# A change to a kernel

A Trainium2 kernel in raw Bass. Each change is traced through the code before it is run; then its result is given, and at the end why.

## The inputs

From the reference program:

~~~python
kernel_name = 'mk_vit_tower_postln_d1_tok_img768_r4_a96de0'
~~~

The reference program's inputs, by name, type and shape:

~~~text
x: float32 [64, 3, 518, 518]
L0_tok_cls_token: float32 [1, 1, 192]
L0_tok_W: float32 [192, 6912]
L0_tok_b: float32 [192]
L0_attn_U_Q: float32 [96, 192]
L0_attn_V_Q: float32 [192, 96]
L0_attn_U_K: float32 [96, 192]
L0_attn_V_K: float32 [192, 96]
L0_attn_U_V: float32 [96, 192]
L0_attn_V_V: float32 [192, 96]
L0_attn_bias_q: float32 [192]
L0_attn_bias_k: float32 [192]
L0_attn_bias_v: float32 [192]
L0_attn_M_U: float32 [16, 64]
L0_attn_M_V: float32 [64, 16]
L0_ffn_Wr: float32 [192, 8]
L0_ffn_br: float32 [8]
L0_ffn_Wfc: float32 [8, 192, 768]
L0_ffn_bfc: float32 [8, 768]
L0_ffn_Wproj: float32 [8, 768, 192]
L0_ffn_bproj: float32 [8, 192]
~~~

## The kernel

This version passes the check below. Parts that the changes do not touch are left out, as marked.

~~~python
from contextlib import ExitStack
import numpy as np
import concourse.bass as bass
from concourse import mybir
F32 = mybir.dt.float32
I32 = mybir.dt.int32
ALU = mybir.AluOpType
ACT = mybir.ActivationFunctionType
AXX = mybir.AxisListType.X
P = 128
N = 518
HALF = N // 2
KEEP = 96
NE = KEEP // 2 + 1
U = 4 * NE
V = 2 * NE
NL = 6
LEFT = [0, 129, 130, HALF, 388, 389]
FOLD = np.arange(1, P + 1)
FOLDED = [FOLD, HALF - FOLD, HALF + FOLD, N - FOLD]
B, C, E = 64, 3, 192
IMAGES = B * C
STAGE = 48
BINS, BINSZ = 16, 2304
# ... lines 25 to 28 left out
EH = E // 2
S = BINS + 1
T = S * B
HEADS, HD, RANK, RM = 12, 16, 96, 64
HH = HEADS // 2
EXPERTS, FF = 8, 768
FC = FF // P
TILES = -(-T // P)
EPS = 1e-5
# ... lines 38 to 50 left out
def radial_rows():
# ... lines 52 to 59 left out
    at = np.arange(BINS)[:, None, None] * BINSZ + bin_doubles()[None]
# ... lines 61 to 78 left out
def dft_phase(nc, d, scratch, weight, rows, ident, spare):
    LB = IMAGES * NL // P
    PRE = 3
    XB = 4
# ... lines 83 to 88 left out
    LOW = P // XB
    MH = P // 2
    assert STAGES % 2 == 0 and PARTS < STEPS - 1 and NU * PARTS == V
    with ExitStack() as ctx:
        sb = lambda n, s: ctx.enter_context(nc.sbuf_tensor(n, s, F32))
        ps = lambda n: ctx.enter_context(nc.psum_tensor(n, [P, 512], F32))
        sem = lambda n: ctx.enter_context(nc.semaphore(n))
# ... lines 96 to 105 left out
        full = sb("full", [P, 4, U])
# ... lines 107 to 119 left out
        full_in, tables_in = sem("full_in"), sem("tables_in")
# ... lines 121 to 135 left out
        added = sem("added")
# ... lines 137 to 142 left out
        def _(sp):
# ... lines 144 to 149 left out
            def load_low(n, i):
                rows = bass.ds(n, 1) if not isinstance(n, int) else slice(n, n + 1)
                at = i * LOW
# ... lines 153 to 156 left out
            sp.dma_start(full[:], d["full"]).then_inc(full_in, 16)
# ... lines 158 to 161 left out
            sp.dma_start(ktab[:], d["ktab"]).then_inc(tables_in, 16)
            for m in range(LB):
# ... lines 164 to 170 left out
                if m < XB:
                    load_image(m, m)
                    at = m * LOW
                    sp.dma_start(low[at + NL:at + 2 * NL, 0, :], d["left"]).then_inc(tables_in, 16)
                    sp.dma_start(low[at:at + NL, 1, :], d["left"]).then_inc(tables_in, 16)
# ... lines 176 to 189 left out
            for dst, src in ((rows, "rows"), (ident, "ident")):
                sp.dma_start(dst[:], d[src]).then_inc(preloaded, 16)
            piece = JC * C * E // STEPS
            for s in range(STAGES):
                def refill(k, s=s):
                    for i in range(XB):
                        n = k * XB + (s * STAGE + i + XB)
                        done = k * XB + (s * STAGE + i + 1)
                        if not isinstance(k, int):
                            n, done = sp.snap(n), sp.snap(done)
                        one = bass.ds(n, 1) if not isinstance(n, int) else slice(n, n + 1)
                        sp.wait_ge(folded_y, done)
                        sp.dma_start(image[:, i], d["x"][one].rearrange("a p r x -> (a p) r x"))\
                            .then_inc(image_in[i], 16)
                        if i == 2:
                            group = k + (s * STEPS + 1)
                            sp.wait_ge(low_used, group if isinstance(k, int) else sp.snap(group))
# ... lines 207 to 230 left out
        def _(pe):
# ... lines 232 to 260 left out
            def leftovers(base, peeled):
# ... lines 262 to 265 left out
                for t in range(2):
                    for slot in range(XB):
                        rows = slice(slot * LOW, slot * LOW + 2 * NL)
# ... lines 269 to 293 left out
            pe.wait_ge(tables_in, 16 * (1 + 2 * XB))
# ... lines 295 to 299 left out
        def _(dve):
# ... lines 301 to 310 left out
            def fold_columns(n, j, peeled):
# ... lines 312 to 317 left out
                for k, op in ((0, ALU.add), (1, ALU.subtract)):
                    ins = nc.vector.tensor_tensor(
                        fold_x[:, i, 2 * k:2 * k + 2].rearrange("p a u -> p (a u)"), a, b, op)
                ins.then_inc(folded_x, 1)
            def combine(n, j, peeled):
# ... lines 323 to 328 left out
                nc.vector.tensor_tensor(parts[:, i, 1], a, b, ALU.add).then_inc(parts_done, 1)
# ... lines 330 to 348 left out
        def _(act):
# ... lines 350 to 356 left out
            def copy_high(n, j, peeled):
# ... lines 358 to 361 left out
                nc.scalar.copy(high[:, i], rows_ps[i][1][:, 0:2 * U]).then_inc(high_copied, 1)
            def copy_second(n, j, peeled):
# ... lines 364 to 367 left out
                src = cols_ps[j % XB][0:V, U:2 * U].rearrange("p (t v) -> p t v", t=2)
                nc.scalar.copy(second[:, i].rearrange("p (t v) -> p t v", t=2), src[:, ::-1])\
                    .then_inc(second_copied, 1)
            def square(n, j, peeled):
                i = j % 2
                act.wait_ge(parts_done, n + 1)
                if not peeled:
                    act.wait_ge(added, n - 1)
# ... lines 376 to 378 left out
            def root(n, j, half, at):
                one = slice(at, at + 1) if isinstance(at, int) else bass.ds(at, 1)
                dst = mags[0:V, half, :, :, one].rearrange("p u s a -> p s (u a)")
                nc.scalar.activation(dst, power2[:, j % 2].rearrange("p (s u) -> p s u", s=2), ACT.Sqrt)\
                    .then_inc(rooted, 1)
            def steps(base, peeled, entry=None, at=None):
                for j in range(XB):
# ... lines 386 to 388 left out
                    if not (peeled and j < 2):
                        act.wait_ge(added, base + j - 1)
# ... lines 391 to 403 left out
            act.wait_ge(added, n - 1)
# ... lines 405 to 407 left out
            act.wait_ge(added, n)
            root(n - 1, 1, (STAGES - 1) % 2, STAGE - 1)
        @block.gpsimd
        def _(pool):
            def add(n, j, peeled):
# ... lines 413 to 416 left out
                ins = nc.gpsimd.tensor_tensor(power2[:, i].rearrange("p (w v) -> p w v", w=2),
                                              squares[:, i, :, 0:V], squares[:, i, ::-1, V:U], ALU.add)
                ins.then_inc(added, 1)
# ... lines 420 to 427 left out
HS = HH * S
# ... lines 429 to 434 left out
RB = 4
def head_masks():
    f, r = np.arange(EH) // HD, np.arange(HS) // S
    of_head = (f[:, None] == np.arange(HH)).astype(np.float32)
    feat_feat = (f[:, None] == f).astype(np.float32)
    row_feat = (r[:, None] == f).astype(np.float32)
    return of_head, feat_feat, row_feat
def token_attention_phase(nc, d, scratch, weight, rows, ident, tables, h1, logits):
    with ExitStack() as ctx:
        sb = lambda n, s, t=F32: ctx.enter_context(nc.sbuf_tensor(n, s, t))
        sem = lambda n: ctx.enter_context(nc.semaphore(n))
# ... lines 446 to 451 left out
        pair_rows = sb("pair_rows", [P, E])
        tokens = sb("tokens", [EH, 2, S, B])
        down = sb("down", [EH, 3, 2, RANK])
        up = sb("up", [RANK, 3, E])
# ... lines 456 to 459 left out
        feat_feat = sb("feat_feat", [EH, EH])
        row_feat = sb("row_feat", [HS, EH])
# ... lines 462 to 470 left out
        top = sb("top", [P, GROUPS, GB // QI, HH])
        total = sb("total", [P, GROUPS, GB // QI, HH])
        probs = sb("head_probs", [P, 2, GB // QI, HH, S])
        probs_t = sb("head_probs_t", [HS, 2, GB // QI, QI, QP])
        ones = sb("ones", [EH, EH])
# ... lines 476 to 481 stand in the diff
         up_copied, qm_mm, qm_copied, k_spread, low_spread, v_mm, v_copied, score_mm, top_done, shifted,
         exp_done, summed, inverted, weights_done, turned_mm, probs_copied, out_mm, residual_done, mean_mm,
         centred, sq_done, var_mm, var_read, rooted, rstd_done, normed, logits_mm, logits_done) = [
             sem(n) for n in (
                 "weights_in tables_in zero_set pad_set ones_set mixed_in mixed_out gathers_begun parted chunk_used offset_done "
                 "pair_copied turn_mm tokens_done mixer_mm mixer_done low_mm low_qk_copied low_v_copied up_mm up_copied "
                 "qm_mm qm_copied k_spread low_spread v_mm v_copied score_mm top_done shifted exp_done summed inverted "
                 "weights_done turned_mm probs_copied out_mm residual_done mean_mm centred sq_done var_mm var_read rooted "
                 "rstd_done normed logits_mm logits_done").split()]
        value_bank = (bank[0], bank[1], bank[6])
# ... lines 492 to 498 stand in the diff
        wide = lambda a: a.rearrange("p (s b) -> p s b", b=B)
        images = lambda bg: slice(bg * GB, (bg + 1) * GB)
        of = lambda bg: slice(bg * GC, (bg + 1) * GC)
        block = ctx.enter_context(nc.Block())
        @block.sync
        def _(sp):
            for dst, src in loads:
                sp.dma_start(dst[:], d[src]).then_inc(weights_in, 16)
            sp.wait_ge(mixed_in, 16 * 2 * MIXED)
            mixed = scratch["power"][DOUBLES:].rearrange("(f p) (g s i) -> f s p g i", p=P, s=2, i=STAGE)
            for f in range(MIXED):
                for sign in range(2):
                    slot = sign * MIXED + f
                    src = gathered[:, slot // 2, slot % 2].rearrange("p (g s i) -> p s g i", s=2, i=STAGE)
                    sp.dma_start(mixed[f, sign], src[:, sign]).then_inc(mixed_out, 16)
# ... lines 514 to 521 stand in the diff
        def _(pool):
            def gather(slot, column, signal, source=scratch["power"]):
                nc.gpsimd.indirect_dma_start(
                    gathered[:, slot // 2, slot % 2], None, source,
                    bass.IndirectOffsetOnAxis(ap=rows[:, column:column + 1], axis=0)).then_inc(signal, 16)
            for f in range(2 * MIXED):
                gather(f, BINS * JP + f, mixed_in, scratch["power"][0:DOUBLES])
            pool.wait_ge(mixed_out, 16 * 2 * MIXED)
            pool.sem_inc(gathers_begun, 1)
            for p in range(PAIRS):
                for c in range(SLICES):
                    if p:
                        pool.wait_ge(parted, (p - 1) * JP + (c + 1) * SJ)
                        pool.sem_inc(gathers_begun, 1)
# ... lines 536 to 539 left out
        def _(pe):
            def multiply(p, j, acc):
                n = p * JP + j
                pe.wait_ge(parted, n + 1)
                by_channel = by_sign[:, n % RB].rearrange("p s (m c) -> p s c m", c=C)
                for k in range(2):
                    for c in range(C):
                        mm = nc.tensor.matmul(acc, by_channel[:, k, c], weight[:, 2 * j + k, c],
                                              start=j == 0 and k == 0 and c == 0,
                                              stop=j == JP - 1 and k == 1 and c == C - 1)
                mm.then_inc(chunk_used, 1)
            def turn(c):
                pe.wait_ge(pair_copied, c)
                for h in range(2):
                    mm = nc.tensor.matmul(bank[1][0:EH, h * P:(h + 1) * P], pair_rows[:, h * EH:(h + 1) * EH],
                                          ident[:], start=True, stop=True)
                mm.then_inc(turn_mm, 1)
            def low(c, first):
# ... lines 558 to 561 left out
                for x in range(3):
                    for h in range(2):
                        src = flat(tokens[:, h, 0:1]) if first else \
# ... lines 565 to 588 left out
            def pair(p, first):
                acc = bank[6 * (p % 2)][:, 0:E]
# ... lines 591 to 602 left out
            pe.wait_ge(weights_in, 16 * len(loads))
# ... lines 604 to 655 left out
            def mean(bg):
                pe.wait_ge(ones_set, 1)
# ... lines 658 to 672 left out
            def route(lo, hi):
                pe.wait_ge(normed, -(-min(hi * P, T) // GC))
                for t in range(lo, hi):
                    for h in range(2):
                        mm = nc.tensor.matmul(bank[5][:, t * EXPERTS:(t + 1) * EXPERTS],
                                              h1[:, h, t * P:(t + 1) * P], tables["w_router"][:, h],
                                              start=h == 0, stop=h == 1)
                mm.then_inc(logits_mm, 1)
            pe.wait_ge(pad_set, 2)
# ... lines 682 to 684 left out
            for g in range(GROUPS + 3):
                if g + 1 < GROUPS:
                    scores(g + 1)
                    values(g + 1)
                if g < GROUPS:
                    turned(g)
                if 1 <= g <= GROUPS:
                    weighted(g - 1)
                if g >= 3 and g % 2:
                    mean((g - 3) // 2)
                if g == GROUPS + 1:
                    pe.wait_ge(tables_in, 16 * (len(tables) + 1))
                    route(0, GC // P)
                if g >= 4 and g % 2 == 0:
                    variance((g - 4) // 2)
            for bg in range(1, NBG):
                route(bg * GC // P, (bg + 1) * GC // P if bg < NBG - 1 else TILES)
        @block.scalar
        def _(act):
            def square(bg):
# ... lines 705 to 707 left out
                for h in range(2):
                    ins = nc.scalar.activation(sq[:, h], h1[:, h, of(bg)], ACT.Square)
                ins.then_inc(sq_done, 1)
            def part(p, j):
                n = p * JP + j
                act.wait_ge(chunk_in[j], 32 * (p + 1))
                if n >= RB:
                    act.wait_ge(chunk_used, n - RB + 1)
                src = gathered[:, j].rearrange("p n (g s i) -> p s n g i", s=2, i=STAGE)
                for k in range(2):
                    ins = nc.scalar.copy(by_sign[:, n % RB, k].rearrange("p (n g i) -> p n g i", n=2, i=STAGE),
                                         src[:, k])
                ins.then_inc(parted, 1)
            def copy_rows(c):
                act.wait_ge(chunk_used, c * JP)
                if c >= 2:
                    act.wait_ge(turn_mm, c - 1)
                nc.scalar.copy(pair_rows[:], bank[6 * ((c - 1) % 2)][:, 0:E]).then_inc(pair_copied, 1)
            def copy_low(c):
# ... lines 727 to 730 left out
                nc.scalar.copy(low_qk[:, :, 0:n],
# ... lines 732 to 742 left out
            def spread_low(bg):
                if bg >= 2:
                    act.wait_ge(v_mm, (bg - 1) * (GB // 2))
                src = low_v[:, :, images(bg)].rearrange("p (o s) b -> p b o s", o=1)
                nc.scalar.copy(low_heads[:, bg % 2], src.to_broadcast([RANK, GB, HH, S]))\
# ... lines 748 to 755 left out
            for g in range(GROUPS):
# ... lines 757 to 761 left out
                nc.scalar.copy(probs_t[:, g % 2].rearrange("p c a q -> p (c a q)"), bank[3][0:HS, :])\
# ... lines 763 to 765 left out
                if g >= 4 and g % 2 == 0:
                    square((g - 4) // 2)
            square(NBG - 2)
# ... lines 769 to 772 left out
                root(bg)
            square(NBG - 1)
            root(NBG - 1)
        @block.vector
        def _(dve):
            V_ = nc.vector
            V_.memset(ones[:], 1.0 / E).then_inc(ones_set, 1)
            V_.memset(h1[:, :, T:], 0.0).then_inc(pad_set, 1)
            V_.memset(zero[:], 0.0).then_inc(zero_set, 1)
            V_.memset(qm[:, :, B * S:], 0.0).then_inc(pad_set, 1)
            by_position = lambda a: a.rearrange("p (b s) -> p s b", s=S)
            dve.wait_ge(weights_in, 16 * len(loads))
            for h in range(2):
                V_.tensor_scalar(offset[:, h, 1:S], code[:, h, 1:S], tok_bias[:, h:h + 1], None, ALU.add)
                ins = V_.tensor_scalar(offset[:, h, 0:1], code[:, h, 0:1], cls[:, h:h + 1], None, ALU.add)
            ins.then_inc(offset_done, 1)
            dve.wait_ge(mixer_mm, 1)
            V_.scalar_tensor_tensor(out=mixer[:], in0=bank[5][0:EH, 0:EH], scalar=float(HD) ** -0.5,
                                    in1=feat_feat[:], op0=ALU.mult, op1=ALU.mult).then_inc(mixer_done, 1)
            dve.wait_ge(offset_done, 1)
            V_.tensor_copy(tokens[:, :, 0, :], offset[:, :, 0:1].to_broadcast([EH, 2, B])).then_inc(tokens_done, 1)
            for c in range(PAIRS + 1):
                n = width(c)
                if c:
                    dve.wait_ge(turn_mm, c)
                    for h in range(2):
                        o = offset[:, h, at(c)].rearrange("p (s o) -> p s o", o=1).to_broadcast([EH, 2, B])
                        ins = V_.tensor_tensor(tokens[:, h, at(c)], wide(bank[1][0:EH, h * P:(h + 1) * P]), o,
                                               ALU.add)
                    ins.then_inc(tokens_done, 1)
                dve.wait_ge(low_qk_copied, c + 1)
                V_.tensor_copy(low_v[:, at(c)], wide(bank[2][0:RANK, 2 * P:2 * P + n])).then_inc(low_v_copied, 1)
# ... lines 805 to 807 left out
                for h in range(2):
                    V_.tensor_scalar(q[:, h, 0:n], bank[3][0:EH, h * P:h * P + n], bias[:, 0, h:h + 1], None,
                                     ALU.add)
                    ins = V_.tensor_scalar(k[:, h].rearrange("p b s -> p s b")[:, at(c)],
                                           wide(bank[3][0:EH, (2 + h) * P:(2 + h) * P + n]),
                                           bias[:, 1, h:h + 1], None, ALU.add)
                ins.then_inc(up_copied, 1)
                dve.wait_ge(qm_mm, c + 1)
                for h in range(2):
                    ins = V_.tensor_copy(by_position(qm[:, h, 0:B * S])[:, at(c)],
                                         wide(bank[4][0:EH, h * P:h * P + n]))
                ins.then_inc(qm_copied, 1)
            by_head = of_head[:].rearrange("p (o h q) -> p o h q", o=1, q=1).to_broadcast([EH, GB, HH, S])
            def spread_k(g):
# ... lines 822 to 825 left out
                V_.tensor_tensor(k_heads[:, g % 2], v.to_broadcast([EH, GB, HH, S]), by_head, ALU.mult)\
# ... lines 827 to 829 left out
            def less_top(g):
                dve.wait_ge(score_mm, g + 1)
                x = bank[2][:, 0:GB // QI * HS].rearrange("p (c h s) -> p c h s", c=GB // QI, h=HH)
                V_.tensor_reduce(top[:, g], x, AXX, ALU.max).then_inc(top_done, 1)
# ... lines 834 to 836 left out
                V_.tensor_tensor(probs[:, g % 2], x, along(top[:, g]), ALU.subtract).then_inc(shifted, 1)
            def weights(g):
                dve.wait_ge(exp_done, g + 1)
                V_.tensor_reduce(total[:, g], probs[:, g % 2], AXX, ALU.add).then_inc(summed, 1)
# ... lines 841 to 845 left out
            def value_rows(v):
                bg = v // 2
                for i in range(v % 2 * (GB // 4), (v % 2 + 1) * (GB // 4)):
# ... lines 849 to 853 left out
                    V_.tensor_tensor(v_heads[:, bg % 2, 2 * i:2 * i + 2].rearrange("p b h f -> p (b h) f"),
                                     value_bank[n % 3][0:HS, 0:2 * E].rearrange("p (a f) -> p a f", a=4),
                                     mask, ALU.mult).then_inc(v_copied, 1)
# ... lines 857 to 863 left out
            def centre(bg):
                dve.wait_ge(mean_mm, bg + 1)
                dve.wait_ge(residual_done, 2 * bg + 2)
                for h in range(2):
                    ins = V_.tensor_tensor(h1[:, h, of(bg)].rearrange("p (b s) -> p b s", s=S),
                                           tokens[:, h, :, images(bg)].rearrange("p s b -> p b s"),
                                           bank[7][0:EH, 0:GC].rearrange("p (b s) -> p b s", s=S), ALU.subtract)
                ins.then_inc(centred, 1)
            def variance(bg):
                dve.wait_ge(var_mm, bg + 1)
                V_.tensor_scalar(rstd[:, bg], bank[7][0:EH, 0:GC], EPS, None, ALU.add).then_inc(var_read, 1)
            def norm(bg):
# ... lines 876 to 879 left out
                for h in range(2):
                    x = h1[:, h, of(bg)]
                    ins = V_.tensor_tensor(x, x, rstd[:, bg], ALU.mult)
                ins.then_inc(normed, 1)
# ... lines 884 to 908 left out
                norm(bg)
            dve.wait_ge(logits_mm, NBG)
            V_.tensor_tensor(logits[:], bank[5][:, 0:TILES * EXPERTS].rearrange("p (t e) -> p t e", e=EXPERTS),
                             tables["b_router"][:], ALU.add).then_inc(logits_done, 1)
            dve.wait_ge(logits_done, 1)
# ... lines 914 to 919 stand in the diff
    rows = {
        "counts": np.broadcast_to(count, (TILES, EXPERTS)),
        "limits": np.broadcast_to(P * np.arange(TILES, dtype=np.float32), (EXPERTS, TILES)),
        "upto": np.tril(np.ones((EXPERTS, EXPERTS), np.float32)),
        "tile_no": np.broadcast_to(np.arange(NT, dtype=np.float32)[:, None], (NT, EXPERTS)),
    }
# ... lines 926 to 931 stand in the diff
    return {
        "w_router": [EH, 2, EXPERTS], "before": [P, P], "b_proj": [EXPERTS, E],
        "b_router": [P, TILES, EXPERTS],
        "counts": [P, TILES, EXPERTS],
        "limits": [P, EXPERTS, TILES],
# ... lines 937 to 947 stand in the diff
        sem = lambda n: ctx.enter_context(nc.semaphore(n))
        all_ones = sb("all_ones", [P, P])
# ... lines 950 to 956 stand in the diff
        ahead = sb("ahead", [P, TILES + 1, EXPERTS])
        need = sb("need", [P, EXPERTS, TILES])
        tri = sb("tri", [P, EXPERTS, EXPERTS])
        past = sb("past", [P, NT, EXPERTS])
        per_expert = sb("per_expert", [P, 3, EXPERTS])
        gate_t = sb("gate_t", [EXPERTS, TILES, P])
        stat = sb("stat", [P, 10, TILES])
        slots = sb("slots", [P, 2, TILES], I32)
        owner_f = sb("owner_f", [P, NT])
        owner = sb("owner", [P, NT], I32)
# ... lines 967 to 984 stand in the diff
        y_in = [sem(f"e_y_in{i}") for i in range(TILES // TG)]
        block = ctx.enter_context(nc.Block())
        @block.sync
        def _(sp):
            def load(j, i):
                at = bass.ds(j, 1) if not isinstance(j, int) else slice(j, j + 1)
                e = sp.value_load(owner[0:1, at], min_val=0, max_val=EXPERTS - 1)
                one = bass.ds(e, 1)
                sp.dma_start(w_fc[:, i], d["w_fc"][one].rearrange("a p h f -> (a p) h f")).then_inc(w_in[i], 16)
                sp.dma_start(b_fc[:, i], d["b_fc"][one].rearrange("a p f -> (a p) f")).then_inc(w_in[i], 16)
                sp.dma_start(w_proj[:, i], d["w_proj"][one].rearrange("a p c f -> (a p) c f"))\
                    .then_inc(w_in[i], 16)
            def load_rows(j, i):
# ... lines 998 to 1007 stand in the diff
            sp.wait_ge(scattered, 32 * TILES)
            for i in range(XT):
                load_rows(i, i)
            with sp.Fori(0, NT // XT - 1) as k:
                for i in range(XT):
                    j = sp.snap(k * XT + i)
                    done = sp.snap(j + 1)
                    following = sp.snap(j + XT)
# ... lines 1016 to 1032 stand in the diff
            for t in range(TILES):
                r = tile_rows[t]
                pool.wait_ge(rows_copied, t + 1)
# ... lines 1036 to 1051 stand in the diff
                if t >= 2:
                    pe.wait_ge(rows_copied, t - 1)
                for h in range(2):
                    mm = nc.tensor.matmul(bank[2 + t % 2][:, h * EH:(h + 1) * EH], h1[:, h, t * P:(t + 1) * P],
                                          ident[0:EH, 0:EH], start=True, stop=True)
                mm.then_inc(rows_mm, 1)
            pe.wait_ge(ones_set, 1)
# ... lines 1059 to 1064 left out
            for t in range(TILES):
                if t >= 2:
                    pe.wait_ge(turned, t - 1)
                nc.tensor.transpose(bank[4 + t % 2][0:EXPERTS, 0:P], gate[:, t], ident[:]).then_inc(turn_mm, 1)
            for t in range(TILES):
                pe.wait_ge(turned, t + 1)
                if t >= 2:
                    pe.wait_ge(based, t - 1)
                nc.tensor.matmul(bank[6 + t % 2][:, 0:E], gate_t[:, t], b_proj[:], start=True, stop=True)\
                    .then_inc(base_mm, 1)
            pe.wait_ge(based, TILES)
            def turn(j, i, q, peeled):
# ... lines 1077 to 1079 left out
                for h in range(2):
                    mm = nc.tensor.matmul(bank[q][0:EH, h * P:(h + 1) * P], slot_rows[:, i, h * EH:(h + 1) * EH],
                                          ident[:], start=True, stop=True)
# ... lines 1083 to 1095 left out
            def down(j, i, q, peeled):
                pe.wait_ge(fc_act, FC * (j + 1))
                if not peeled:
                    pe.wait_ge(proj_copied, j - 1)
                for f in range(FC):
                    mm = nc.tensor.matmul(bank[6 + q][:, 0:E], hidden[:, q, f], w_proj[:, i, f],
                                          start=f == 0, stop=f == FC - 1)
                mm.then_inc(proj_mm, 1)
# ... lines 1104 to 1109 left out
            with pe.Fori(1, NT // XT) as k:
# ... lines 1111 to 1115 left out
            up(NT - 1, XT - 1, 1, False)
            down(NT - 2, XT - 2, 0, False)
            down(NT - 1, XT - 1, 1, False)
        @block.scalar
        def _(act):
            act.wait_ge(exp_in, 1)
# ... lines 1122 to 1128 stand in the diff
                    act.wait_ge(proj_mm, j - 1)
                for f in range(FC):
                    if f % 3 == 0:
                        act.wait_ge(fc_mm, 2 * j + f // 3 + 1)
                    nc.scalar.activation(hidden[:, q, f], bank[2 + 2 * q + f // 3][:, f % 3 * P:(f % 3 + 1) * P],
                                         ACT.Gelu_apprx_tanh, bias=b_fc[:, i, f:f + 1]).then_inc(fc_act, 1)
            for i in range(XT):
                gelu(i, i, i < 2)
            with act.Fori(1, NT // XT) as k:
                for i in range(XT):
# ... lines 1139 to 1145 stand in the diff
            step = [0]
            def then(ins):
                step[0] += 1
                ins.then_inc(chain, 1)
                dve.wait_ge(chain, step[0])
            def spread(a, n, w):
                return a.rearrange("p (t o) -> p t o", o=1).to_broadcast([P, n, w])
            def repeat(a, n, w):
                return a.rearrange("p (o t) -> p o t", o=1).to_broadcast([P, n, w])
            tok = lambda a: spread(a, TILES, EXPERTS)
            V_ = nc.vector
            V_.memset(all_ones[:], 1.0).then_inc(ones_set, 1)
            then(V_.memset(ahead[:, 0], 0.0))
            then(V_.tensor_reduce(stat[:, 0], logits[:], AXX, ALU.max))
            V_.tensor_tensor(probs[:], logits[:], tok(stat[:, 0]), ALU.subtract).then_inc(exp_in, 1)
            dve.wait_ge(exp_done, 1)
            then(V_.tensor_reduce(stat[:, 1], probs[:], AXX, ALU.add))
            then(V_.reciprocal(stat[:, 1], stat[:, 1]))
            then(V_.tensor_tensor(probs[:], probs[:], tok(stat[:, 1]), ALU.mult))
            def best(src, onehot, value):
                then(V_.tensor_reduce(value, src, AXX, ALU.max))
                then(V_.tensor_tensor(far[:], src, tok(value), ALU.is_lt))
                then(V_.scalar_tensor_tensor(out=far[:], in0=far[:], scalar=float(EXPERTS), in1=counts[:],
                                             op0=ALU.mult, op1=ALU.add))
                then(V_.tensor_reduce(stat[:, 6], far[:], AXX, ALU.min))
                then(V_.tensor_tensor(onehot[:], counts[:], tok(stat[:, 6]), ALU.is_equal))
            best(probs[:], best_one, stat[:, 2])
            then(V_.scalar_tensor_tensor(out=rest[:], in0=best_one[:], scalar=-2.0, in1=probs[:],
                                         op0=ALU.mult, op1=ALU.add))
            best(rest[:], next_one, stat[:, 3])
            then(V_.tensor_tensor(rest[:], best_one[:], next_one[:], ALU.add))
            V_.tensor_tensor(picked[:], rest[:], valid[:], ALU.mult).then_inc(routed, 1)
            then(V_.tensor_tensor(stat[:, 7], stat[:, 2], stat[:, 3], ALU.add))
# ... lines 1179 to 1184 stand in the diff
            dve.wait_ge(rank_mm, 1)
            total = bank[1][:, 256:256 + TILES * EXPERTS].rearrange("p (t e) -> p t e", e=EXPERTS)
            for t in range(TILES):
                then(V_.tensor_tensor(ahead[:, t + 1], total[:, t], ahead[:, t], ALU.add))
            then(V_.tensor_tensor(need[:], spread(ahead[:, TILES], EXPERTS, TILES), limits[:], ALU.is_gt))
            then(V_.tensor_reduce(per_expert[:, 0], need[:], AXX, ALU.add))
            then(V_.tensor_tensor(tri[:], repeat(per_expert[:, 0], EXPERTS, EXPERTS), upto[:], ALU.mult))
            then(V_.tensor_reduce(per_expert[:, 1], tri[:], AXX, ALU.add))
            then(V_.tensor_tensor(past[:], repeat(per_expert[:, 1], NT, EXPERTS), tile_no[:], ALU.is_le))
            then(V_.tensor_reduce(owner_f[:], past[:], AXX, ALU.add))
            then(V_.tensor_scalar(owner[:], owner_f[:], float(EXPERTS - 1), None, ALU.min))
            then(V_.tensor_tensor(per_expert[:, 2], per_expert[:, 1], per_expert[:, 0], ALU.subtract))
            then(V_.tensor_scalar(per_expert[:, 2], per_expert[:, 2], float(P), None, ALU.mult))
            rank = bank[1][:, 0:TILES * EXPERTS].rearrange("p (t e) -> p t e", e=EXPERTS)
            then(V_.tensor_tensor(slot_of[:], rank, ahead[:, 0:TILES], ALU.add))
            then(V_.tensor_tensor(slot_of[:], slot_of[:], repeat(per_expert[:, 2], TILES, EXPERTS), ALU.add))
            for k, onehot in enumerate((best_one, next_one)):
                then(V_.tensor_tensor(of_slot[:], slot_of[:], onehot[:], ALU.mult))
                then(V_.tensor_reduce(stat[:, 6 + k], of_slot[:], AXX, ALU.add))
            V_.tensor_copy(slots[:], stat[:, 6:8]).then_inc(placed, 1)
            for t in range(TILES):
                dve.wait_ge(turn_mm, t + 1)
                V_.tensor_copy(gate_t[:, t], bank[4 + t % 2][0:EXPERTS, 0:P]).then_inc(turned, 1)
# ... lines 1208 to 1268 stand in the diff
        ident = sb("ident", [P, P])
        h1 = sb("h1", [EH, 2, TILES * P])
        token_rows = sb("token_rows", [P, TILES, E])
        logits = sb("logits", [P, TILES, EXPERTS])
        tables = {name: sb(name + "_table", shape) for name, shape in expert_tables().items()}
        with ExitStack() as until_tokens:
            weight = until_tokens.enter_context(nc.sbuf_tensor("weight", [P, JC, C, E], F32))
# ... lines 1276 to 1282 stand in the diff
    flat = x.reshape(B * C, N, N)
    src = np.array([b * C + c for b, c in order])
    rows = np.concatenate(FOLDED)
    main = np.empty((IMAGES, P, 4, 4 * P), np.float32)
    cols = np.empty((IMAGES, NL, 4, P), np.float32)
    for n, k in enumerate(src):
        image = flat[k]
        picked = image[rows]
        main[n] = picked[:, rows].reshape(4, P, 4 * P).transpose(1, 0, 2)
        cols[n] = picked[:, LEFT].T.reshape(NL, 4, P)
    left = flat[src][:, LEFT]
    chunks = lambda a: np.ascontiguousarray(
        a.reshape(-1, P, 4, P).transpose(0, 3, 2, 1))
    corner = left[:, :, LEFT].reshape(-1, P, NL).transpose(0, 2, 1)
    per_half = lambda a: np.ascontiguousarray(
        np.asarray(a).reshape(2, EH, -1).transpose(1, 0, 2))
    w = {name: np.asarray(a) for name, a in w.items()}
    of_head, feat_feat, row_feat = head_masks()
    tab = trig(np.concatenate(FOLDED)).reshape(4, P, U).transpose(1, 0, 2)
    return {
        "x": main,
        "x_cols": chunks(cols),
        "x_rows": chunks(left[:, :, rows].reshape(IMAGES, NL, 4, P)),
        "x_corner": np.ascontiguousarray(corner),
        "ktab": folded_trig(), "full": np.ascontiguousarray(tab), "left": trig(LEFT),
        "rows": radial_rows(), "code": position_code(),
        "tok_w": np.ascontiguousarray(
            np.asarray(L0_tok_W).reshape(E, C, BINSZ)[:, :, bin_doubles()].reshape(E, C, JP, P, 2)
            .transpose(3, 2, 4, 1, 0).reshape(P, JC, C, E)),
        "tok_b": per_half(np.asarray(L0_tok_b))[:, :, 0],
        "cls": per_half(np.asarray(L0_tok_cls_token).reshape(E))[:, :, 0],
        "down": np.ascontiguousarray(np.stack([per_half(w["L0_attn_V_" + n]) for n in "QKV"], 1)),
        "up": np.ascontiguousarray(np.stack([w["L0_attn_U_" + n] for n in "QKV"], 1)),
        "bias": np.ascontiguousarray(np.stack([per_half(w["L0_attn_bias_" + n])[:, :, 0] for n in "qkv"], 1)),
        "m_u": np.ascontiguousarray(np.tile(np.asarray(w["L0_attn_M_U"]).T, (1, HH))),
        "m_v": np.ascontiguousarray(np.tile(w["L0_attn_M_V"], (1, HH))),
        "of_head": of_head, "feat_feat": feat_feat, "row_feat": row_feat,
        "w_router": per_half(w["L0_ffn_Wr"]),
        "b_router": np.ascontiguousarray(np.broadcast_to(np.asarray(w["L0_ffn_br"]), (P, TILES, EXPERTS))),
        "ident": np.eye(P, dtype=np.float32),
# ... lines 1323 to 1341 left out
    return run(nc, [arrays], core_ids=[0]).results[0]["tokens_out"]
~~~

## The check

Each version is built for the chip and then run in the instruction-level simulator with its race detector on. The run must end, and the outputs must be finite and agree with the reference within bounds. A version can fail by a data race, a semaphore race, a deadlock, NaN or inf, wrong values, a read of memory that it has not written, or a refusal by the build. The simulator fills memory that was never written with NaN and refuses most reads of bytes that still belong to an earlier tile.

## Change 1, to the kernel above

~~~diff
--- before.py
+++ after.py
@@ -475,15 +475,15 @@
         ones = sb("ones", [EH, EH])
         sq = sb("sq", [EH, 2, GC])
         rstd = sb("rstd", [EH, NBG, GC])
-        zero = sb("zero", [P, E])
+        blank = sb("blank", [P, WIDE])
         bank = [ctx.enter_context(nc.psum_tensor(f"bank{i}", [P, 512], F32)) for i in range(8)]
-        (weights_in, tables_in, zero_set, pad_set, ones_set, mixed_in, mixed_out, gathers_begun, parted, chunk_used, offset_done,
+        (weights_in, tables_in, pad_set, ones_set, mixed_in, mixed_out, gathers_begun, parted, chunk_used, offset_done,
          pair_copied, turn_mm, tokens_done, mixer_mm, mixer_done, low_mm, low_qk_copied, low_v_copied, up_mm,
          up_copied, qm_mm, qm_copied, k_spread, low_spread, v_mm, v_copied, score_mm, top_done, shifted,
          exp_done, summed, inverted, weights_done, turned_mm, probs_copied, out_mm, residual_done, mean_mm,
          centred, sq_done, var_mm, var_read, rooted, rstd_done, normed, logits_mm, logits_done) = [
              sem(n) for n in (
-                 "weights_in tables_in zero_set pad_set ones_set mixed_in mixed_out gathers_begun parted chunk_used offset_done "
+                 "weights_in tables_in pad_set ones_set mixed_in mixed_out gathers_begun parted chunk_used offset_done "
                  "pair_copied turn_mm tokens_done mixer_mm mixer_done low_mm low_qk_copied low_v_copied up_mm up_copied "
                  "qm_mm qm_copied k_spread low_spread v_mm v_copied score_mm top_done shifted exp_done summed inverted "
                  "weights_done turned_mm probs_copied out_mm residual_done mean_mm centred sq_done var_mm var_read rooted "
@@ -492,7 +492,7 @@
         chunk_in = [sem(f"chunk_in{j}") for j in range(JP)]
         loads = [(code, "code"), (tok_bias, "tok_b"), (cls, "cls"), (down, "down"), (up, "up"),
                  (bias, "bias"), (m_u, "m_u"), (m_v, "m_v"), (of_head, "of_head"),
-                 (feat_feat, "feat_feat"), (row_feat, "row_feat")]
+                 (feat_feat, "feat_feat"), (row_feat, "row_feat"), (blank, "blank")]
         width = lambda c: B if c == 0 else P
         at = lambda c: slice(0, 1) if c == 0 else slice(2 * c - 1, 2 * c + 1)
         flat = lambda a: a.rearrange("p s b -> p (s b)")
@@ -513,9 +513,9 @@
                     sp.dma_start(mixed[f, sign], src[:, sign]).then_inc(mixed_out, 16)
             for name, dst in tables.items():
                 sp.dma_start(dst[:], d[name]).then_inc(tables_in, 16)
-            sp.wait_ge(zero_set, 1)
+            sp.wait_ge(weights_in, 16 * len(loads))
             sp.dma_start(scratch["slots"].rearrange("(n p) e -> p n e", p=P),
-                         zero[:].rearrange("p (n e) -> p n e", n=1).to_broadcast([P, NT, E]))\
+                         blank[:].rearrange("p (n e) -> p n e", n=1).to_broadcast([P, NT, WIDE]))\
                 .then_inc(tables_in, 16)
             sp.wait_ge(tables_in, 16 * (len(tables) + 1))
         @block.gpsimd
@@ -778,7 +778,6 @@
             V_ = nc.vector
             V_.memset(ones[:], 1.0 / E).then_inc(ones_set, 1)
             V_.memset(h1[:, :, T:], 0.0).then_inc(pad_set, 1)
-            V_.memset(zero[:], 0.0).then_inc(zero_set, 1)
             V_.memset(qm[:, :, B * S:], 0.0).then_inc(pad_set, 1)
             by_position = lambda a: a.rearrange("p (b s) -> p s b", s=S)
             dve.wait_ge(weights_in, 16 * len(loads))
@@ -914,6 +913,7 @@
 NT = (2 * T - EXPERTS) // P + EXPERTS
 SLOTS = NT * P
 TG = 3
+WIDE = E + 2
 def routing_tables():
     before = np.triu(np.ones((P, P), np.float32), 1)
     count = np.arange(EXPERTS, dtype=np.float32)
@@ -926,6 +926,11 @@
     out = {n: np.ascontiguousarray(np.broadcast_to(a, (P,) + a.shape)) for n, a in rows.items()}
     valid = (np.arange(TILES)[None] * P + np.arange(P)[:, None] < T).astype(np.float32)
     out["valid"] = np.ascontiguousarray(np.repeat(valid[:, :, None], EXPERTS, 2))
+    token = np.arange(TILES)[None] * P + np.arange(P)[:, None]
+    out["dest"] = np.ascontiguousarray((2 * token[:, :, None] + np.arange(2)).astype(np.float32))
+    blank = np.zeros((P, WIDE), np.float32)
+    blank[:, E] = 2 * T + np.arange(P)
+    out["blank"] = blank
     out["before"] = before
     return out
 def expert_tables():
@@ -937,11 +942,15 @@
         "upto": [P, EXPERTS, EXPERTS],
         "tile_no": [P, NT, EXPERTS],
         "valid": [P, TILES, EXPERTS],
+        "dest": [P, TILES, 2],
     }
-def expert_phase(nc, d, h1, logits, ident, tables, scratch, rows, out):
+def expert_phase(nc, d, h1, logits, ident, tables, scratch, out):
     XT = 4
     assert NT % XT == 0 and TILES % TG == 0
     tile_rows = [min(P, T - t * P) for t in range(TILES)]
+    full = T // P
+    pieces = [(t, min(t + TG, full), P) for t in range(0, full, TG)] + [(full, TILES, T - full * P)]
+    assert TILES == full + 1 and full % TG
     RT = [P, TILES, EXPERTS]
     with ExitStack() as ctx:
         sb = lambda n, s, t=F32: ctx.enter_context(nc.sbuf_tensor(n, s, t))
@@ -950,7 +959,7 @@
         before, b_proj = tables["before"], tables["b_proj"]
         counts, limits, upto, tile_no, valid = [tables[n] for n in "counts limits upto tile_no valid".split()]
         acc = sb("acc", [P, TILES, E])
-        square = sb("square", [P, TG, E])
+        send = sb("send", [P, TILES, 2, WIDE])
         results = sb("results", [P, TILES, 2, E])
         (probs, far, best_one, next_one, rest, picked, gate, slot_of, of_slot) = [sb(n, RT) for n in (
             "probs far best_one next_one rest picked gate slot_of of_slot").split()]
@@ -967,18 +976,22 @@
         w_fc = sb("w_fc", [EH, XT, 2, FF])
         w_proj = sb("w_proj", [P, XT, FC, E])
         b_fc = sb("b_fc", [P, XT, FC])
-        slot_rows = sb("slot_rows", [P, XT, E])
+        slot_rows = sb("slot_rows", [P, XT, WIDE])
+        slot_gate = sb("slot_gate", [P, XT])
+        slot_dest = sb("slot_dest", [P, XT], I32)
+        moments = sb("moments", [P, TILES, 6])
+        mean_var = sb("mean_var", [P, TILES, 2])
         features = sb("features", [EH, 2, 2, P])
         hidden = sb("hidden", [P, 2, FC, P])
         result = sb("result", [P, XT, E])
         bank = [ctx.enter_context(nc.psum_tensor(f"ebank{i}", [P, 512], F32)) for i in range(8)]
         (rows_mm, rows_copied, exp_in, exp_done, routed, rank_mm, placed,
          turn_mm, turned, base_mm, based, scattered, feat_mm, feat_copied, fc_mm, fc_act,
-         proj_mm, proj_copied, chain, std_in, std_done, out_ready, out_left, ones_set, added) = [
+         proj_mm, proj_copied, chain, slot_read, std_in, std_done, out_ready, out_left, ones_set) = [
              sem("e_" + n) for n in (
                  "rows_mm rows_copied exp_in exp_done routed rank_mm placed "
                  "turn_mm turned base_mm based scattered feat_mm feat_copied fc_mm fc_act "
-                 "proj_mm proj_copied chain std_in std_done out_ready out_left ones_set added").split()]
+                 "proj_mm proj_copied chain slot_read std_in std_done out_ready out_left ones_set").split()]
         w_in = [sem(f"e_w_in{i}") for i in range(XT)]
         x_in = [sem(f"e_x_in{i}") for i in range(XT)]
         y_out = [sem(f"e_y_out{i}") for i in range(XT)]
@@ -998,10 +1011,6 @@
                 at = bass.ds(j, 1) if not isinstance(j, int) else slice(j, j + 1)
                 src = scratch["slots"].rearrange("(n p) e -> n p e", p=P)[at]
                 sp.dma_start(slot_rows[:, i], src.rearrange("a p e -> (a p) e")).then_inc(x_in[i], 16)
-            def store(j, i):
-                at = bass.ds(j, 1) if not isinstance(j, int) else slice(j, j + 1)
-                dst = scratch["results"].rearrange("(n p) e -> n p e", p=P)[at]
-                sp.dma_start(dst.rearrange("a p e -> (a p) e"), result[:, i]).then_inc(y_out[i], 16)
             sp.wait_ge(placed, 1)
             for i in range(XT):
                 load(i, i)
@@ -1016,17 +1025,18 @@
                     sp.wait_ge(proj_mm, done)
                     load_rows(following, i)
                     load(following, i)
-                    sp.wait_ge(proj_copied, done)
-                    store(j, i)
             for i in range(XT):
-                sp.wait_ge(proj_copied, NT - XT + i + 1)
-                store(NT - XT + i, i)
+                sp.wait_ge(y_out[i], 16 * (NT // XT))
+            for t0, t1, r in pieces:
+                src = scratch["results"][2 * t0 * P:2 * (t0 * P + (t1 - t0) * r)]
+                sp.dma_start(results[0:r, t0:t1].rearrange("p t k e -> p t (k e)"),
+                             src.rearrange("(t p k) e -> p t (k e)", p=r, k=2)).then_inc(y_in[t0 // TG], 16)
             rows_out = out.rearrange("b s e -> (b s) e")
-            for t in range(TILES):
-                if t % TG == 0:
-                    sp.wait_ge(out_ready, t // TG + 1)
-                sp.dma_start(rows_out[t * P:t * P + tile_rows[t]], acc[0:tile_rows[t], t]).then_inc(out_left, 16)
-            sp.wait_ge(out_left, 16 * TILES)
+            for t0, t1, r in pieces:
+                sp.wait_ge(out_ready, t0 // TG + 1)
+                sp.dma_start(rows_out[t0 * P:t0 * P + (t1 - t0) * r].rearrange("(t p) e -> p t e", p=r),
+                             acc[0:r, t0:t1]).then_inc(out_left, 16)
+            sp.wait_ge(out_left, 16 * len(pieces))
         @block.gpsimd
         def _(pool):
             pool.wait_ge(placed, 1)
@@ -1036,16 +1046,14 @@
                 for k in range(2):
                     nc.gpsimd.indirect_dma_start(
                         scratch["slots"], bass.IndirectOffsetOnAxis(ap=slots[0:r, k, t:t + 1], axis=0),
-                        rows[0:r, t], None).then_inc(scattered, 16)
-            for i in range(XT):
-                pool.wait_ge(y_out[i], 16 * (NT // XT))
-            for t in range(TILES):
-                r = tile_rows[t]
-                for k in range(2):
-                    nc.gpsimd.indirect_dma_start(
-                        results[0:r, t, k], None, scratch["results"],
-                        bass.IndirectOffsetOnAxis(ap=slots[0:r, k, t:t + 1], axis=0))\
-                        .then_inc(y_in[t // TG], 16)
+                        send[0:r, t, k], None).then_inc(scattered, 16)
+            for j in range(NT):
+                i = j % XT
+                pool.wait_ge(slot_read, j + 1)
+                pool.wait_ge(proj_copied, j + 1)
+                nc.gpsimd.indirect_dma_start(
+                    scratch["results"], bass.IndirectOffsetOnAxis(ap=slot_dest[:, i:i + 1], axis=0),
+                    result[:, i], None).then_inc(y_out[i], 16)
         @block.tensor
         def _(pe):
             for t in range(TILES):
@@ -1122,7 +1130,9 @@
             nc.scalar.activation(probs[:], probs[:], ACT.Exp).then_inc(exp_done, 1)
             for t in range(TILES):
                 act.wait_ge(rows_mm, t + 1)
-                nc.scalar.copy(rows[:, t], bank[2 + t % 2][:, 0:E]).then_inc(rows_copied, 1)
+                for k in range(2):
+                    ins = nc.scalar.copy(send[:, t, k, 0:E], bank[2 + t % 2][:, 0:E])
+                ins.then_inc(rows_copied, 1)
             def gelu(j, i, peeled):
                 q = i % 2
                 if not peeled:
@@ -1139,7 +1149,7 @@
                     gelu(k * XT + i, i, False)
             for g in range(TILES // TG):
                 act.wait_ge(std_in, g + 1)
-                v = stat[:, 8, g * TG:(g + 1) * TG]
+                v = mean_var[:, g * TG:(g + 1) * TG, 1]
                 nc.scalar.activation(v, v, ACT.Sqrt).then_inc(std_done, 1)
         @block.vector
         def _(dve):
@@ -1179,6 +1189,8 @@
             then(V_.reciprocal(stat[:, 7], stat[:, 7]))
             for k in range(2):
                 then(V_.tensor_tensor(stat[:, 4 + k], stat[:, 2 + k], stat[:, 7], ALU.mult))
+            V_.tensor_copy(send[:, :, :, E], tables["dest"][:])
+            V_.tensor_copy(send[:, :, :, E + 1].rearrange("p t k -> p k t"), stat[:, 4:6])
             then(V_.tensor_tensor(gate[:], best_one[:], tok(stat[:, 4]), ALU.mult))
             then(V_.tensor_tensor(rest[:], next_one[:], tok(stat[:, 5]), ALU.mult))
             V_.tensor_tensor(gate[:], gate[:], rest[:], ALU.add).then_inc(routed, 1)
@@ -1208,61 +1220,62 @@
             for t in range(TILES):
                 dve.wait_ge(base_mm, t + 1)
                 dve.wait_ge(rows_copied, t + 1)
-                V_.tensor_tensor(acc[:, t], bank[6 + t % 2][:, 0:E], rows[:, t], ALU.add).then_inc(based, 1)
-            def copy_features(j, q, peeled):
+                V_.tensor_tensor(acc[:, t], bank[6 + t % 2][:, 0:E], send[:, t, 0, 0:E], ALU.add).then_inc(based, 1)
+            def copy_features(j, i, peeled):
+                q = i % 2
                 dve.wait_ge(feat_mm, j + 1)
+                if not (isinstance(j, int) and j < XT):
+                    dve.wait_ge(y_out[i], 4 * (j - i))
+                V_.tensor_copy(slot_gate[:, i:i + 1], slot_rows[:, i, E + 1:])
+                V_.tensor_copy(slot_dest[:, i:i + 1], slot_rows[:, i, E:E + 1]).then_inc(slot_read, 1)
                 if not peeled:
                     dve.wait_ge(fc_mm, 2 * (j - 1))
                 V_.tensor_copy(features[:, q].rearrange("p h n -> p (h n)"), bank[q][0:EH, 0:2 * P])\
                     .then_inc(feat_copied, 1)
-            def copy_result(j, i, peeled):
+            def copy_result(j, i):
                 dve.wait_ge(proj_mm, j + 1)
-                if not peeled:
-                    dve.wait_ge(y_out[i], 4 * (j - i))
-                V_.tensor_copy(result[:, i], bank[6 + i % 2][:, 0:E]).then_inc(proj_copied, 1)
+                dve.wait_ge(slot_read, j + 1)
+                V_.tensor_scalar(result[:, i], bank[6 + i % 2][:, 0:E], slot_gate[:, i:i + 1], None, ALU.mult)\
+                    .then_inc(proj_copied, 1)
             for j in range(2 * XT):
-                copy_features(j, j % 2, j < 2)
+                copy_features(j, j % XT, j < 2)
                 if j >= 2:
-                    copy_result(j - 2, (j - 2) % XT, j - 2 < XT)
+                    copy_result(j - 2, (j - 2) % XT)
             with dve.Fori(2, NT // XT) as k:
                 for i in range(XT):
-                    copy_features(k * XT + i, i % 2, False)
-                    copy_result(k * XT + i - 2, (i - 2) % XT, False)
+                    copy_features(k * XT + i, i, False)
+                    copy_result(k * XT + i - 2, (i - 2) % XT)
             for j in (NT - 2, NT - 1):
-                copy_result(j, j % XT, False)
+                copy_result(j, j % XT)
             for g in range(TILES // TG):
-                ts = slice(g * TG, (g + 1) * TG)
-                a = acc[:, ts]
-                wide = lambda v: spread(v[:, ts], TG, E)
-                dve.wait_ge(y_in[g], 32 * TG)
-                for t in range(g * TG, (g + 1) * TG):
-                    r = tile_rows[t]
-                    for k in range(2):
-                        n = 2 * t + k
-                        if k:
-                            dve.wait_ge(added, n)
-                        ins = V_.scalar_tensor_tensor(out=acc[0:r, t], in0=results[0:r, t, k],
-                                                      scalar=stat[0:r, 4 + k, t:t + 1], in1=acc[0:r, t],
-                                                      op0=ALU.mult, op1=ALU.add)
-                        ins.then_inc(added, 1)
-                dve.wait_ge(added, 2 * TG * (g + 1))
-                then(V_.tensor_reduce(stat[:, 9, ts], a, AXX, ALU.add))
-                then(V_.tensor_scalar(stat[:, 9, ts], stat[:, 9, ts], 1.0 / E, None, ALU.mult))
-                then(V_.tensor_tensor(a, a, wide(stat[:, 9]), ALU.subtract))
-                then(V_.tensor_tensor(square[:], a, a, ALU.mult))
-                then(V_.tensor_reduce(stat[:, 8, ts], square[:], AXX, ALU.add))
-                v = stat[:, 8, ts]
-                V_.tensor_scalar(v, v, 1.0 / E, EPS, ALU.mult, ALU.add).then_inc(std_in, 1)
+                tiles = range(g * TG, (g + 1) * TG)
+                dve.wait_ge(y_in[g], 16 * sum(t0 // TG == g for t0, t1, r in pieces))
+                for k in range(2):
+                    for t in tiles:
+                        a = acc[0:tile_rows[t], t]
+                        ins = V_.tensor_tensor(a, a, results[0:tile_rows[t], t, k], ALU.add)
+                    then(ins)
+                for t in tiles:
+                    ins = V_.bn_stats(moments[:, t], acc[:, t])
+                then(ins)
+                for t in tiles:
+                    ins = V_.bn_aggr(mean_var[:, t], moments[:, t])
+                then(ins)
+                v = mean_var[:, tiles.start:tiles.stop, 1]
+                V_.tensor_scalar(v, v, EPS, None, ALU.add).then_inc(std_in, 1)
                 dve.wait_ge(std_done, g + 1)
                 then(V_.reciprocal(v, v))
-                V_.tensor_tensor(a, a, wide(stat[:, 8]), ALU.mult).then_inc(out_ready, 1)
+                for t in tiles:
+                    ins = V_.tensor_scalar(acc[:, t], acc[:, t], mean_var[:, t, 0:1], mean_var[:, t, 1:2],
+                                           ALU.subtract, ALU.mult)
+                ins.then_inc(out_ready, 1)
 def vit_tower(nc, d, out):
     scratch = {
         "power": nc.dram_tensor("power", [DOUBLES + MIXED * P, 2 * IMAGES], F32).ap(),
         "left_cols": nc.dram_tensor("left_cols", [IMAGES, NL, U], F32).ap(),
         "left_rows": nc.dram_tensor("left_rows", [IMAGES, NL, U], F32).ap(),
-        "slots": nc.dram_tensor("slot_rows_dram", [SLOTS, E], F32).ap(),
-        "results": nc.dram_tensor("results_dram", [SLOTS, E], F32).ap(),
+        "slots": nc.dram_tensor("slot_rows_dram", [SLOTS, WIDE], F32).ap(),
+        "results": nc.dram_tensor("results_dram", [2 * T + P, E], F32).ap(),
     }
     with ExitStack() as ctx:
         sb = lambda n, s: ctx.enter_context(nc.sbuf_tensor(n, s, F32))
@@ -1276,7 +1289,7 @@
             rows = until_tokens.enter_context(nc.sbuf_tensor("rows", [P, BINS * JP + 2 * MIXED], I32))
             dft_phase(nc, d, scratch, weight, rows, ident, token_rows[:].rearrange("p t e -> p (t e)"))
             token_attention_phase(nc, d, scratch, weight, rows, ident, tables, h1, logits)
-        expert_phase(nc, d, h1, logits, ident, tables, scratch, token_rows, out)
+        expert_phase(nc, d, h1, logits, ident, tables, scratch, out)
 def layout(x, L0_tok_cls_token, L0_tok_W, L0_tok_b, **w):
     x = np.asarray(x)
     order = [((b - B // 2) % B, (c - C // 2) % C) for b in range(B) for c in range(C)]
~~~

### Trace

1. The diff in order:
   - Attention phase: `zero` becomes `blank` [P, WIDE], loaded by DMA. `zero_set` goes, and the fill of `scratch["slots"]` waits on `weights_in`.
   - Tables: `WIDE = E + 2`, `dest` and `blank` are added.
   - Expert buffers: `square` goes; `send`, `slot_gate`, `slot_dest`, `moments` and `mean_var` arrive; `slot_rows` widens; `added` becomes `slot_read`.
   - SP: the stores go; a piecewise load of `results` and piecewise output arrive.
   - Pool: sends `send` rows, then scatters `result` by `slot_dest`.
   - ACT: two copies per tile; Sqrt runs on `mean_var`.
   - DVE: fills the `send` columns, reads gate and destination, scales the result, and uses bn_stats.
   - DRAM: `slots` is [3072, 194] and `results` is [2T+P, E].

2. Constants. T = 17·64 = 1088, TILES = 9, NT = (2176−8)//128 + 8 = 24, SLOTS = 3072. `full` = 8, so `pieces` is (0,3,128), (3,6,128), (6,8,128), (8,9,64). Both assertions hold: 9 == 8+1, and 8 % 3 = 2.

3. Is `blank` written before the fill reads it? It is in `loads`, and SP executes `sp.wait_ge(weights_in, 16 * len(loads))`, the full total of those DMAs. The fill puts `blank[p]` in row n·128+p: zeros, destination 2176+p, gate 0. `tables_in` still receives len(tables)+1 DMAs. `pad_set` keeps its two memsets. Both semaphore name lists lose `zero_set` at the same place. In the expert list, `slot_read` sits after `chain` in both, and `added` leaves the end of both. These close.

4. Space. `send` is 9·2·194·4 = 13968 bytes per partition, against 2304 for the removed `square`. The expert buffers total about 102 KiB and the outer ones about 21 KiB, against roughly 208 KiB usable. There is ample room. The earlier phases grow by only tens of bytes.

5. Are all columns of `send` written before Pool reads them? ACT writes 0:E for both k and increments `rows_copied` on the second copy. DVE writes E from `tables["dest"]`, and E+1 from `stat[:, 4:6]`, which is [P,2,9] and matches `p k t`. Both DVE copies precede the copy that increments `placed`. Pool waits for `placed` and for `rows_copied` ≥ t+1. Every partition is covered. ACT and DVE write different columns, and `acc` reads only 0:E after `rows_copied`. Closed.

6. `slot_rows[:, i]` is now also read by DVE. DVE first waits `feat_mm` ≥ j+1, which follows the row load that PE consumed. Can SP overwrite it too early? SP waits `proj_mm` ≥ j+1; that needs `fc_act`, then `fc_mm`, then `feat_copied` for j, and `feat_copied` follows both small copies in DVE's queue. Closed by `sp.wait_ge(proj_mm, done)`.

7. Reuse of `slot_dest`, `slot_gate` and `result`. For j = 0..3 there is no wait. For j = 4, i = 0: `y_out[0]` ≥ 4·4 = 16, scatter 0 complete. For j = 8: 32, scatters 0 and 4. For j = 23, i = 3: 80, five scatters. `copy_result(j)` comes later on DVE, so the same wait guards `result`. `slot_read` ≥ j+1 precedes the scaling read. Does this cycle? Scatter j−4 needs `copy_result(j-4)`, issued on DVE before `copy_features(j)`, since results lag features by two. No deadlock. SP finally waits 16·6 = 96 on each `y_out[i]`.

8. Operands. The gate is a [P,1] fp32 scalar on a PSUM input; the destination is a fp32 to int32 copy whose values reach at most 2303. Row indices stay below 2T+P = 2304. Result times gate, plus the earlier base with gated bias, equals the former weighted sum. Blank rows carry gate zero.

9. Do two scatters write the same DRAM row? Real rows have 2·token+k, each used once. Blank slots carry 2176+p, distinct inside one tile, but 3072−2176 = 896 slots are blank and tiles that follow the last expert's are wholly blank, so several tiles name the same dump rows. Pool's waits for scatter j+1 are `slot_read` and `proj_copied`, neither of which follows scatter j's completion. Only j and j+4 are ordered, through `y_out`. The Trainium skill states under "DMA: Bandwidth & Descriptors" that two DMAs through one queue are not ordered in their writes. So dump-row writes of neighbouring scatters can overlap. Nothing reads rows 2176 and above: the last piece ends at 2·(1024+64) = 2176. Values are therefore unaffected; only a detector resolving the indirect rows, and not counting Pool's queue as an order, would report it. The kernel above already leaves scatters into `scratch["slots"]` unordered, but on distinct rows, so it does not decide this.

10. Loading `results`: "(t p k) e -> p t (k e)" reads row 2·(t·128+p)+k, all written by scatters that SP has waited for. `y_in[2]` gets two DMAs, and DVE waits 16·2 = 32; groups 0 and 1 wait 16. Rows 64..127 of tile 8 are never read from `results`.

11. Tail. The k = 0 adds end in `then` before the k = 1 adds read `acc`. bn_stats on 192 values gives six numbers, bn_aggr gives mean and variance, each followed by `then`. EPS is added, ACT takes the root after `std_in`, DVE takes the reciprocal after `std_done` and chains it. (acc − mean)·rstd then follows, with two fp32 scalars. `acc` in the padded partitions is finite from the base step. Output pieces wait `out_ready` 1, 2, 3, 3, and `out_left` reaches 64 = 16·4.

12. Forecast: the ordinary buffers, counts and values close. The riskiest new access is the repeated dump-row scatter in step 9. It is a real unordered write pair, harmless to values, and a report of it depends on how indirect destinations are tracked. For the rows that matter, `sp.wait_ge(y_out[i], 16 * (NT // XT))` closes the read. A pass is somewhat likelier than a reported data race.

Verdict before the run: it passes the check (chance of passing: 57 in 100).

### Result

The version failed with a data race.

~~~text
RaceCondition: Single-core race (core 0)
WRITE(results_dram) without proper synchronization with prior op WRITE(results_dram) that updates e_y_out2 to 32, but this WRITE only waited on e_y_out2 >= 16. Both are SDMA packets (numbered per (queue, engine) ring, over the whole run, in the order their producers registered them): prior is packet #176 on SWDGE queue 0 (qPoolDynamic) engine 0; current is packet #177 on SWDGE queue 0 (qPoolDynamic) engine 0: same ring (engine 0), but no packet from #176 up to (not including) #177 carries DMB or WB, and a bit on the later packet itself orders nothing before it. Remedy: DMB or WB on the earlier [cut]
Prior Instruction I-5152 :  PL DMACopy out=[dt.float32@results_dram_set:[[192, 2304], [1, 192]]] in=[dt.float32@result_set+384:[[768, 128], [1, 192]], dt.int32@slot_dest_set+2:[[4, 128], [1, 1]], R[Pool_last_index_5150]] queue=qPoolDynamic mode=Copy oob_is_err=True cce_op=AluOpType.bypass single_packet=False ant_dge_precooked=False  update:S[e_y_out2]+=16
Current Instruction I-5157 :  PL DMACopy out=[dt.float32@results_dram_set:[[192, 2304], [1, 192]]] in=[dt.float32@result_set+576:[[768, 128], [1, 192]], dt.int32@slot_dest_set+3:[[4, 128], [1, 1]], R[Pool_last_index_5155]] queue=qPoolDynamic mode=Copy oob_is_err=True cce_op=AluOpType.bypass single_packet=False ant_dge_precooked=False  update:S[e_y_out3]+=16
~~~

## Trying a fix

Step 9 found it. I-5152 is scatter 6, taking `e_y_out2` to 32; I-5157 is scatter 7, from `result_set+576`. Both can write dump rows of `results_dram`. The current write's wait, `e_y_out2 >= 16`, covers scatter 2, not scatter 6. Packets #176 and #177 share a ring that does not order writes. Pool must wait for each preceding scatter.

~~~diff
--- before.py
+++ after.py
@@ -1050,4 +1050,6 @@
             for j in range(NT):
                 i = j % XT
+                if j:
+                    pool.wait_ge(y_out[(j - 1) % XT], 16 * ((j - 1) // XT + 1))
                 pool.wait_ge(slot_read, j + 1)
                 pool.wait_ge(proj_copied, j + 1)
~~~

Scatter 7 now waits for `y_out[2]` at 32, and each earlier pair is ordered likewise, so all dump-row writes form one chain. The next increment of a waited semaphore comes from scatter j+3, issued after the wait. DVE needs only scatter j-4, so no cycle arises. No memory is added. The remaining risk is the new tail, such as the bn_stats layout or the piecewise loads, which the race may have hidden. Chance of passing: 88 in 100.

The patched version passed the check.

The pass confirms that chaining the scatters removes the race; the patched version was not run on a chip. The fault is cured, with more order than needed: scatters that share no row now wait too, giving up their overlap. "Pool must wait for each preceding scatter" is false. Giving each blank slot its own destination, in `blank`, its fill and a larger `results_dram`, would also separate the writes.

## Why change 1 failed

The rule comes from the message: on one ring, without a wait or an explicit drain that covers the earlier write, it is not ordered before a later one unless a packet from the earlier one up to (not including) the later one carries DMB or WB. The Trainium skill's DMA page agrees that descriptors of one queue may finish writing out of order. Before the change, result stores went to disjoint tile ranges.

Only the checker objects: loads of results end at row 2176, so on a chip (not run) the clash would touch rows nothing reads.

The trace in hindsight. Step 9 found the fault and then discounted it. It established "So dump-row writes of neighbouring scatters can overlap" but let "Nothing reads rows 2176 and above" soften the verdict, though the check fails on a data race whether or not the bytes are read. It also left open whether Pool's queue counts as an order, right after citing the skill's statement that it does not. The broadcast of `blank` to NT tiles and Pool's two waits were enough to make a reported data race the likelier forecast.

"Only j and j+4 are ordered" is too narrow: the `y_out` waits run in sequence on DVE, and `copy_result(j)` stands there after `copy_features(j+2)`, whose wait covers scatter j−2. Through `proj_copied`, scatter j so follows all scatters up to j−2, except that j = 22 and 23 follow only those up to 19. Before that tail only neighbours are unordered. The patched version orders the tail as well.

The comparison with the scatters into `scratch["slots"]` was right: distinct rows protected them. "Only a detector resolving the indirect rows" was too narrow, since one that took each scatter as a write of the whole tensor would report the pair too. The "about 102 KiB" of step 4 is 102560 bytes by the printed buffers, about 100 KiB, and its outer "about 21 KiB" is about 20; neither decides anything. The run showed no second fault.

To carry over. When padding slots of an indirect scatter are sent to dump rows, check that scatters in flight together never share a row, because the check reports unordered writes to the same bytes even where nothing reads them.
